# Graph neural network layer with edge attention, gated update and neighbour aggregation

A Trainium2 kernel in raw Bass, and a series of changes to it. Each change is traced through the code, then its result is given.

With N = 100000 nodes the kernel has G = T = 196 groups of GN = 512 rows and T2 = 98 pairs of edge columns. Phase a turns and projects edge rows and writes normalised node rows to h_tab; phase b1 turns each pair of edge columns from o3 through PSUM bank 1 of pt, copies it to SBUF and multiplies it with r_o, and gates and normalises the result, which is scattered into h_tab. Phase b2 gathers h_tab rows on the GpSimd queue, weights them into agg and sums runs of them, while phases d2 and c compute the output rows. Each engine runs its own instruction stream, and counting semaphores such as os_b1, t_b1, oT_b1, mm_b1 and pre_b1 hand slots from one engine to the next. DMA slots use one semaphore per slot, raised by 16 for each transfer.

## The inputs

The reference program's inputs, by name, type and shape:

~~~text
x: float32 [100000, 128]
src: int32 [25000]
dst: int32 [25000]
edge_attr_50: float32 [25000, 50]
edge_weight: float32 [25000]
L0_gnn_W_n2m: float32 [128, 64]
L0_gnn_W_edge: float32 [50, 64]
L0_gnn_W_q: float32 [64, 64]
L0_gnn_b_q: float32 [64]
L0_gnn_W_k: float32 [64, 64]
L0_gnn_b_k: float32 [64]
L0_gnn_W_v: float32 [64, 64]
L0_gnn_b_v: float32 [64]
L0_gnn_W_e: float32 [64, 64]
L0_gnn_W_skip: float32 [64, 64]
L0_gnn_b_skip: float32 [64]
L0_gnn_W_beta: float32 [192, 1]
L0_gnn_W_m2n: float32 [64, 128]
L1_gnn_w1: float32 [128, 128]
L1_gnn_w2: float32 [128, 128]
L1_gnn_b: float32 [128]
~~~

## The kernel

This version passes the check below. Parts that the changes do not touch are left out, as marked.

~~~python
from contextlib import ExitStack
import concourse.bass as bass
from concourse import mybir
F32 = mybir.dt.float32
BF16 = mybir.dt.bfloat16
I32 = mybir.dt.int32
ALU = mybir.AluOpType
ACT = mybir.ActivationFunctionType
AX_X = mybir.AxisListType.X
P = 128
D = 128
DM = 64
R = 50
H = 4
C = DM // H
NJ = 4
GN = NJ * P
U = 4
EPS = 1e-5
TOP = 88.0
FAR = 1e38
NZ = 3
NP = 1
QSCALE = 1.0 / C ** 0.5
def wait(eng, sem, value):
    if not (isinstance(value, int) and value <= 0):
        eng.wait_ge(sem, value)
def live(k, lag, n):
    return not isinstance(k, int) or 0 <= k - lag < n
def back(k, u, it, lag):
    return k - lag, (u - lag) % U, it + (u - lag) // U
def uses(n, slot):
    return -(-(n - slot) // U)
def run_steps(eng, n, lag, step):
    first, whole = max(1, -(-lag // U)), (n - 1) // U
    for k in range(first * U):
        step(k, k % U, k // U)
    with eng.Fori(first, whole) as it:
        for u in range(U):
            step(it * U + u, u, it)
    for k in range(whole * U, n + lag):
        step(k, k % U, k // U)
def gnn_kernel(nc, x, xT, src, dst, ea, eaT, ew, w_n2mT, w_edgeT, w_q, b_q, w_k, b_k, w_v, b_v,
               w_e, w_skip, b_skip, w_beta, w_m2n, w_1, w_2, b_1, out):
    N = x.shape[0]
    E = src.shape[1]
    T = -(-E // (P * U)) * U
    EP = P * T
    G = -(-N // (GN * U)) * U
    assert G == T and G * GN - N < GN and EP - E < T
    VLAST = T - (EP - E)
    T2 = T // 2
    T4 = T // NJ
    G1 = T2 // 2
    GC = G1 + 8
    UV = 12
    h_tab = nc.dram_tensor("h_tab", (N, D), F32, kind="Internal").ap()
    h_two = nc.dram_tensor("h_two", (GC * GN, D), F32, kind="Internal").ap()
    hd_scr = nc.dram_tensor("hd_scr", (T2, P, 2 * D), F32, kind="Internal").ap()
    dst_tab = nc.dram_tensor("dst_s", (EP + 2, 1), I32, kind="Internal").ap()
    ea_s = nc.dram_tensor("ea_s", (EP, R), F32, kind="Internal").ap()
    ea_t = ea_s.rearrange("(p t) r -> p t r", p=P)
    eaT_s = nc.dram_tensor("eaT_s", (T2, R, 2 * P), F32, kind="Internal").ap()
    src_tab = nc.dram_tensor("src_s", (E, 1), I32, kind="Internal").ap()
    ew_tab = nc.dram_tensor("ew_s", (E, 1), F32, kind="Internal").ap()
    dst_s, src_s, ew_s = (tab.rearrange("n a -> a n") for tab in (dst_tab, src_tab, ew_tab))
    with ExitStack() as ctx:
        def sb(name, shape, dt=F32):
            return ctx.enter_context(nc.sbuf_tensor(name, shape, dt))
        def sem(name):
            return ctx.enter_context(nc.semaphore(name))
        pt = ctx.enter_context(nc.psum_tensor("pt", [P, 2, 512], F32))
        pk = ctx.enter_context(nc.psum_tensor("pk", [P, 2, 512], F32))
        pd = ctx.enter_context(nc.psum_tensor("pd", [P, 2, NJ, 256], F32))
# ... lines 75 to 82 left out
        def scan_part(first, n):
            return scan_buf[:, H * first:H * (first + n)].rearrange("p (h t) -> p h t", h=H)
# ... lines 85 to 97 left out
        ring_b = sb("ring_b", [P, U, D])
        pair = sb("pair", [P, 2, 2 * D])
        carg = pair[:, 0, 0:D]
        ea_in = sb("ea_in", [P, 1, R])
        q_sb = sb("q_sb", [P, 2, DM])
        prod = sb("prod", [P, 2, DM])
        o3 = sb("o3", [P, 2, 2 * DM])
        xg = sb("xg", [P, U, GN])
        hd_own = sb("hd_own", [P, 2 * D])
        hd2 = [ring_a[:, 0:2, :].rearrange("p a f -> p (a f)"), ring_a[:, 2:4, :].rearrange("p a f -> p (a f)"),
               ring_b[:, 2:4, :].rearrange("p a f -> p (a f)"), hd_own[:, :]]
        stats_b = sb("stats_b", [P, U, 2, 3])
        lv_b = sb("lv_b", [P, U, 2])
        rs_b = sb("rs_b", [P, U, 2])
        nb_b = sb("nb_b", [P, U, 2])
        xgT = scan_buf[:, 0:U * GN].rearrange("p (u n) -> p u n", u=U)
        hpre = sb("hpre", [P, U, GN])
        hpre_b = scan_buf[:, 2 * GN:4 * GN].rearrange("p (u n) -> p u n", u=U)
        hout_own = sb("hout", [P, 2, GN])
# ... lines 117 to 126 left out
        def rs_of(ju, i):
            return rs[:, ju, i // 2, i % 2:i % 2 + 1]
        def nb_of(ju, i):
            return nb[:, ju, i // 2, i % 2:i % 2 + 1]
        def mean_of(ju, i):
            return stats[:, ju, i // 2, i % 2, 1:2]
# ... lines 133 to 166 left out
        CH = EP // 8
# ... lines 168 to 183 left out
        S = {n: sem(n) for n in (
            "w_in", "fill_e", "pad_in", "ea_cp", "z_cp", "edge_in", "edge_in2", "padded", "id0", "id1", "fills", "gp_fill", "wprod", "wcopy",
            "rows", "r_o", "rows_in", "dsteps", "issued", "drops", "drop_in", "checked", "ordered",
            "g_all", "g_iota", "g_rank", "ranked", "g_one", "g_ea", "g_out", "g_back", "g_turn",
            "t_a", "xsT_a", "kv_a", "q_a", "v_a", "pr_a", "al_a",
            "mm_d1", "cl_d1", "em_d1", "ep_d1", "be_d1", "pre_d1", "bn_d1", "lv_d1", "rs_d1", "nb_d1", "na_d1",
            "sc", "sc_pe", "sc_act",
            "os_b1", "t_b1", "oT_b1", "mm_b1", "cl_b1", "em_b1", "xb_b1", "ep_b1", "be_b1", "pre_b1", "bn_b1",
            "lv_b1", "rs_b1", "h_b1", "na_b1",
            "h_cp", "agg_b2", "run_b2", "t_d2", "hT_d2", "mm_d2", "u_d2", "bn_d2", "lv_d2", "rs_d2", "out_d2", "na_d2",
            "ag_c", "t_c", "tc_c", "mm_c", "u_c", "bn_c", "lv_c", "rs_c", "z_c")}
        ring = {n: [sem(f"{n}{u}") for u in range(U)] for n in (
            "xs_in", "xd_in", "ea_in", "xg_in", "xgT_in", "h_st",
            "hd_st", "h_sc", "hs_in", "hg_in", "z_st", "hd_in", "z_sc")}
        last = T // U * 16
        n0 = N - GN
        def node0(g):
            return n0 if isinstance(g, int) and g == G - 1 else g * GN
        def rows_of(tab, g):
            b = node0(g)
            if isinstance(b, int):
                return tab[b:b + GN, :].rearrange("(p j) f -> p (j f)", j=NJ)
            return tab[bass.ds(b, GN), :].rearrange("(p j) f -> p (j f)", j=NJ)
        def store_group(eng, tab, st, j, ju):
            if isinstance(j, int) and j == G - 1:
                for q in range(U):
                    eng.wait_ge(ring[st][q], last - (16 if q == ju else 0))
            eng.dma_start(rows_of(tab, j), hout[ju]).then_inc(ring[st][ju], 16)
        val_row = val[:, :, :, :].rearrange("p h c t -> p (h c t)")
        hv_in = [sem(f"hv_in{i}") for i in range(UV)]
        def h_rows(g):
            if g < G1:
                return xg[:, g % U, :]
            i = (g - G1) % UV
            return val_row[:, i * GN:(i + 1) * GN]
        def h_sem(g):
            return ring["hg_in"][g % U] if g < G1 else hv_in[(g - G1) % UV]
        def h_uses(g):
            return 16 * (g // U + 1) if g < G1 else 16 * ((g - G1) // UV + 1)
        def bank_of(g):
            return (g - G1 + 1) % 2 if g >= G1 else 0
        block = ctx.enter_context(nc.Block())
        @block.sync
        def _(sp):
# ... lines 228 to 239 left out
            sp.dma_start(ew_t[0:P - 1, :], ew[0:1, 0:(P - 1) * T].rearrange("a (p t) -> (a p) t", t=T))\
                .then_inc(S["edge_in"], 16)
            sp.dma_start(ew_t[P - 1:P, 0:VLAST], ew[0:1, (P - 1) * T:E]).then_inc(S["edge_in"], 16)
            sp.wait_ge(S["drops"], 1)
            sp.dma_start(drop_row, drop_p).then_inc(S["drop_in"], 16)
            sp.wait_ge(S["rows"], 1)
            for i in range(3):
                sp.dma_start(bias3[i:i + 1, :], brow_b[0:1, i, :]).then_inc(S["rows_in"], 16)
            sp.wait_ge(S["r_o"], 1)
            sp.dma_start(r_o[DM:P, 1, :], r_o[0:DM, 0, :]).then_inc(S["rows_in"], 16)
            sp.wait_ge(S["ea_cp"], 16)
            sp.wait_ge(S["ordered"], 1)
            def step_a(k, u, it):
                if live(k, 0, T):
                    if u % 2 == 0:
                        wait(sp, S["kv_a"], k - 2)
                        sp.dma_start(pair[0:R, u // 2, :], eaT_s[k // 2, :, :] if isinstance(k, int)
                                     else eaT_s[bass.ds(it * 2 + u // 2, 1), :, :].rearrange("a r n -> (a r) n"))\
                            .then_inc(ring["ea_in"][u // 2], 16)
                    wait(sp, S["pre_d1"], k - U + 1)
                    sp.dma_start(xg[:, u, :], rows_of(x, k)).then_inc(ring["xg_in"][u], 16)
                    wait(sp, S["mm_d1"], k - U + 1)
                    sp.dma_start(xgT[:, u, :], xT[k, :, :] if isinstance(k, int)
                                 else xT[bass.ds(k, 1), :, :].rearrange("a p n -> (a p) n"))\
                        .then_inc(ring["xgT_in"][u], 16)
                if live(k, 2 * U, T):
                    j, ju, _ = back(k, u, it, 2 * U)
                    wait(sp, S["na_d1"], j + 1)
                    store_group(sp, h_tab, "h_st", j, ju)
            run_steps(sp, T, 2 * U, step_a)
            for q in range(U):
                sp.wait_ge(ring["h_st"][q], last)
            def load_h(g):
                if U <= g < G1:
                    sp.wait_ge(S["u_d2"], g - U + 1)
                elif g >= G1 + UV:
                    sp.wait_ge(S["u_d2"], g - UV + 1)
                if g == G1:
                    sp.wait_ge(S["os_b1"], T2)
                if g == GC:
                    for q in range(U):
                        sp.wait_ge(ring["h_sc"][q], 32 * uses(T2, q))
                sp.dma_start(h_rows(g), rows_of(h_two if g < GC else h_tab, g)).then_inc(h_sem(g), 16)
            for g in range(GC):
                sp.dma_start(rows_of(h_two, g), rows_of(h_tab, g)).then_inc(S["h_cp"], 16)
            sp.wait_ge(S["h_cp"], 16 * GC)
            sp.wait_ge(S["mm_d1"], G)
# ... lines 287 to 289 left out
            for s in range(T2 + 5):
                j, g = s - 5, s // 2 + 2
                if j >= 0:
                    sp.wait_ge(S["h_b1"], j + 1)
                    sp.wait_ge(S["na_b1"], j + 1)
                    sp.dma_start(hd_scr[j, :, :], hd2[j % U]).then_inc(ring["hd_st"][j % U], 16)
                if s % 2 == 1 and U <= g < G1:
                    load_h(g)
# ... lines 298 to 312 left out
        def _(gp):
# ... lines 314 to 376 left out
            for k in range(T):
# ... lines 378 to 380 left out
                gp.indirect_dma_start(out=ring_a[:, u, :], out_offset=None, in_=x[:, :],
                                      in_offset=bass.IndirectOffsetOnAxis(ap=gidx[:, k, 0:1], axis=0))\
                    .then_inc(ring["xs_in"][u], 16)
                gp.indirect_dma_start(out=ring_b[:, u, :], out_offset=None, in_=x[:, :],
                                      in_offset=bass.IndirectOffsetOnAxis(ap=gidx[:, k, 1:2], axis=0))\
                    .then_inc(ring["xd_in"][u], 16)
            for q in range(U):
                gp.wait_ge(ring["h_st"][q], last)
            gp.wait_ge(S["h_cp"], 16 * GC)
            for k in range(T2):
# ... lines 391 to 393 left out
                for i in range(2):
                    gp.indirect_dma_start(out=h_tab[:, :],
                                          out_offset=bass.IndirectOffsetOnAxis(ap=sidx[:, 2 * k + i:2 * k + i + 1], axis=0),
                                          in_=hd2[u][:, i * D:(i + 1) * D], in_offset=None, bounds_check=top_row,
                                          oob_is_err=False).then_inc(ring["h_sc"][u], 16)
            for q in range(U):
                gp.wait_ge(ring["h_sc"][q], 32 * uses(T2, q))
            gp.wait_ge(S["t_a"], T)
            gp.wait_ge(S["mm_b1"], T2)
            for q in range(U):
                gp.wait_ge(ring["hd_st"][q], 16 * uses(T2, q))
            for k in range(T + 3):
                if k < T:
                    u = k % U
                    if k >= U:
                        gp.wait_ge(S["agg_b2"], k - U + 1)
                    gp.indirect_dma_start(out=ring_a[:, u, :], out_offset=None, in_=h_tab[:, :],
                                          in_offset=bass.IndirectOffsetOnAxis(ap=gidx[:, k, 0:1], axis=0))\
                        .then_inc(ring["hs_in"][u], 16)
                j = k - 3
                if j >= 0:
                    gp.wait_ge(ring["hs_in"][j % U], 16 * (j // U + 1))
                    gp.tensor_tensor(agg[:, j, :], ring_a[:, j % U, :], ew_t[:, j:j + 1].to_broadcast([P, D]),
                                     ALU.mult).then_inc(S["agg_b2"], 1)
            for q in range(U):
                gp.wait_ge(ring["z_st"][q], last)
                gp.wait_ge(ring["hs_in"][q], last)
            for k in range(T):
                q, i = k // NJ, k % NJ
                if i == 0:
                    gp.wait_ge(S["z_c"], q + 1)
                gp.indirect_dma_start(out=out[:, :],
                                      out_offset=bass.IndirectOffsetOnAxis(ap=sidx[:, k:k + 1], axis=0),
                                      in_=hout[q % U][:, i * D:(i + 1) * D], in_offset=None, bounds_check=top_row,
                                      oob_is_err=False).then_inc(ring["z_sc"][q % U], 16)
        @block.tensor
        def _(pe):
            pe.wait_ge(S["w_in"], 16 * 16)
            pe.matmul(pk[:, 0, 0:3 * DM], n2mT, kvq_w, start=True, stop=True).then_inc(S["wprod"], 1)
            pe.matmul(pk[0:R, 1, 0:DM], edgeT, e_w, start=True, stop=True).then_inc(S["wprod"], 1)
            pe.matmul(pt[0:DM, 0, 0:P], skip_w, n2mT, start=True, stop=True).then_inc(S["wprod"], 1)
            pe.wait_ge(S["wcopy"], 2)
            pe.matmul(pt[:, 1, 0:D + 1], wnsT, r_c[:, :], start=True, stop=True).then_inc(S["wprod"], 1)
            pe.matmul(pd[0:1, 0, 0, 0:D + 1], bskip, r_c[:, :], start=True, stop=True).then_inc(S["wprod"], 1)
            pe.wait_ge(S["wcopy"], 5)
            pe.wait_ge(S["rows_in"], 4 * 16)
            pe.wait_ge(S["id1"], 1)
            for k in range(T + 1):
                if k > 0:
                    j = k - 1
                    pe.wait_ge(S["xsT_a"], j + 1)
                    pe.wait_ge(ring["ea_in"][j // 2 % 2], 16 * (j // 4 + 1))
                    if j > 1:
                        pe.wait_ge(S["v_a"], j - 1)
# ... lines 448 to 453 left out
                if k < T:
# ... lines 455 to 459 left out
                    pe.transpose(pt[:, u % 2, 0:P], ring_b[:, u, :], ident[:, :])
                    pe.transpose(pt[:, u % 2, P:2 * P], ring_a[:, u, :], ident[:, :]).then_inc(S["t_a"], 1)
                    pe.wait_ge(ring["xgT_in"][u], 16 * (k // U + 1))
                    if k > 1:
                        pe.wait_ge(S["pre_d1"], k - 1)
                    for b in range(2):
                        pe.matmul(pd[:, u % 2, 2 * b:2 * b + 2, 0:D + 1], ones3[:, :], bias_x2,
                                  start=True, stop=False)
                        for j in (2 * b, 2 * b + 1):
                            mm = pe.matmul(pd[:, u % 2, j, 0:D + 1], xgT[:, u, j * P:(j + 1) * P], w_sx[:, 0:D + 1],
                                           start=False, stop=j % 2 == 1)
                    mm.then_inc(S["mm_d1"], 1)
            pe.wait_ge(S["sc"], 1)
            pe.transpose(pt[0:H, 0, 0:P], sum_a[:, 0:H], ident[:, :])
            pe.transpose(pt[0:H, 0, P:2 * P], sum_b[:, 0:H], ident[:, :]).then_inc(S["sc_pe"], 1)
            pe.wait_ge(S["sc"], 2)
            pe.transpose(pt[:, 1, 0:H], cumT[0:H, 0:P], ident[0:H, 0:H]).then_inc(S["sc_pe"], 1)
            pe.wait_ge(S["sc"], 4)
            pe.transpose(pt[0:DM + H, 0, 0:P], sum_a[:, 0:DM + H], ident[:, :])
            pe.transpose(pt[0:DM + H, 0, P:2 * P], sum_b[:, 0:DM + H], ident[:, :]).then_inc(S["sc_pe"], 1)
            pe.wait_ge(S["sc"], 5)
            pe.transpose(pt[:, 1, 0:DM + H], cumT[0:DM + H, 0:P], ident[0:DM + H, 0:DM + H]).then_inc(S["sc_pe"], 1)
            pe.wait_ge(S["sc"], 6)
            def b1_turn(k):
                pe.wait_ge(S["os_b1"], k + 1)
                if k > 0:
                    pe.wait_ge(S["oT_b1"], k)
                pe.transpose(pt[:, 1, 0:P], o3[:, k % 2, :], ident[:, :]).then_inc(S["t_b1"], 1)
            def b1_product(j):
                pe.wait_ge(S["oT_b1"], j + 1)
                if j > 1:
                    pe.wait_ge(S["pre_b1"], j - 1)
                for i in range(2):
                    o = pd_bank[:, j % 2, i, 0:2 * D + 1]
                    pe.matmul(o, ones3[:, :], bias3[:, 0:2 * D + 1], start=True, stop=False)
                    pe.matmul(o, xdT_all[:, 2 * j + i, :], w_sx[:, :], start=False, stop=False)
                    mm = pe.matmul(o, ring_b[:, j % 2, :], r_o[:, i, :], start=False, stop=True)
                mm.then_inc(S["mm_b1"], 1)
            def d2_turn(g):
                pe.wait_ge(h_sem(g), h_uses(g))
                if g == G1:
                    pe.wait_ge(S["oT_b1"], T2)
                elif 0 < g <= G1 + 1:
                    pe.wait_ge(S["hT_d2"], g if g < G1 else g - 1)
                elif g > 0:
                    pe.wait_ge(S["hT_d2"], g - 1)
                for i in range(NJ):
                    mm = pe.transpose(pt[:, bank_of(g), i * P:(i + 1) * P], h_rows(g)[:, i * D:(i + 1) * D], ident[:, :])
                mm.then_inc(S["t_d2"], 1)
            def d2_product(g):
                pe.wait_ge(S["hT_d2"], g + 1)
                if g > 1:
                    pe.wait_ge(S["u_d2"], g - 1)
                pe.matmul(pk[:, g % 2, :].rearrange("p (j f) -> p j f", j=NJ), ones3[:, :], bias_z4,
                          start=True, stop=False)
                for i in range(NJ):
                    mm = pe.matmul(pk[:, g % 2, i * D:(i + 1) * D], xgT[:, g % 2, i * P:(i + 1) * P],
                                   w1_sb[:, :], start=False, stop=i == NJ - 1)
                mm.then_inc(S["mm_d2"], 1)
            b1_turn(0)
            for s in range(T2):
                if s + 1 < T2:
                    b1_turn(s + 1)
                b1_product(s)
                if s % 2 == 0:
                    d2_turn(s // 2)
                    if s > 0:
                        d2_product(s // 2 - 1)
            for g in range(G1, G + 1):
                if g < G:
                    d2_turn(g)
                d2_product(g - 1)
            pe.wait_ge(S["u_d2"], G)
            pe.wait_ge(S["sc"], 7)
            pe.transpose(pt[:, 0, 0:P], sum_a, ident[:, :])
            pe.transpose(pt[:, 0, P:2 * P], sum_b, ident[:, :]).then_inc(S["sc_pe"], 1)
            pe.wait_ge(S["sc"], 8)
            pe.transpose(pt[:, 1, 0:D], cumT[:, 0:P], ident[:, :]).then_inc(S["sc_pe"], 1)
            for k in range(T4 + 1):
                if k < T4:
                    u = k % 2
                    pe.wait_ge(ring["hd_in"][k % U], 16 * (k // U + 1))
                    if k > 1:
                        pe.wait_ge(S["tc_c"], k - 1)
                    for i in range(NJ):
                        pe.transpose(pd_bank[:, u, 0, i * P:(i + 1) * P], xg[:, k % U, i * D:(i + 1) * D], ident[:, :])
                    pe.wait_ge(S["ag_c"], k + 1)
                    for i in range(NJ):
                        mm = pe.transpose(pd_bank[:, u, 1, i * P:(i + 1) * P], agg[:, NJ * k + i, :], ident[:, :])
                    mm.then_inc(S["t_c"], 1)
                if k > 0:
                    j = k - 1
                    pe.wait_ge(S["tc_c"], j + 1)
                    if j > 1:
                        pe.wait_ge(S["u_c"], j - 1)
                    pe.matmul(pk[:, j % 2, :].rearrange("p (j f) -> p j f", j=NJ), ones3[:, :], bias_z4,
                              start=True, stop=False)
                    for i in range(NJ):
                        o = pk[:, j % 2, i * D:(i + 1) * D]
                        pe.matmul(o, xgT[:, j % 2, i * P:(i + 1) * P], w1_sb[:, :], start=False, stop=False)
                        mm = pe.matmul(o, xgT[:, 2 + j % 2, i * P:(i + 1) * P], w2_sb[:, :], start=False,
                                       stop=i == NJ - 1)
                    mm.then_inc(S["mm_c"], 1)
        def inv_std(act, spread, per, log_v, r, mv_sem, lv_sem, rs_sem, j):
            wait(act, mv_sem, j + 1)
            act.activation(log_v, spread, ACT.Ln, bias=eps_c[:, 0:1], scale=per).then_inc(lv_sem, 1)
            wait(act, lv_sem, j + 1)
            act.activation(r, log_v, ACT.Exp, scale=-0.5).then_inc(rs_sem, 1)
        def exp_minus(act, e, logit, cl_sem, em_sem, j):
            act.activation(e, logit, ACT.Relu, bias=top_c[:, 0:1]).then_inc(cl_sem, 1)
            wait(act, cl_sem, j + 1)
            act.activation(e, e, ACT.Exp, bias=top_c[:, 0:1], scale=-1.0).then_inc(em_sem, 1)
        eps_c = sb("eps_c", [P, 1])
        top_c = sb("top_c", [P, 1])
        @block.scalar
        def _(act):
# ... lines 576 to 600 left out
            def scale_rows(ju, n, first=0):
                for i in range(first, n):
                    ins = act.activation(hout[ju][:, i * D:(i + 1) * D], hpre[:, ju, i * D:(i + 1) * D],
                                         ACT.Identity, bias=nb_of(ju, i), scale=rs_of(ju, i))
                return ins
            act.wait_ge(S["z_cp"], 16)
            def step_a(k, u, it):
                if live(k, 1, T):
# ... lines 609 to 612 left out
                    vo = val[:, :, :, j] if isinstance(j, int) else \
                        val[:, :, :, bass.ds(j, 1)].rearrange("p h c a -> p h (c a)")
                    act.activation(vo, kv, ACT.Copy).then_inc(S["v_a"], 1)
                    act.activation(q_sb[:, ju % 2, :], pk[:, ju % 2, 2 * DM:3 * DM], ACT.Copy).then_inc(S["q_a"], 1)
                if live(k, 0, T):
                    wait(act, S["t_a"], k + 1)
                    wait(act, S["kv_a"], k)
                    act.activation((xT_two[:, k:k + 2, :] if isinstance(k, int) else xT_two[:, bass.ds(k, 2), :])
                                   .rearrange("p a n -> p (a n)"), pt[:, u % 2, 0:2 * P], ACT.Copy)\
                        .then_inc(S["xsT_a"], 1)
                    wait(act, S["mm_d1"], k + 1)
                    wait(act, S["pre_d1"], k - 1)
                    exp_minus(act, em[:, u % 2, :], pd[:, u % 2, :, D], S["cl_d1"], S["em_d1"], k)
                if live(k, 3, T):
                    g, gu, itg = back(k, u, it, 3)
                    wait(act, S["nb_d1"], g + 1)
                    wait(act, ring["h_st"][gu], 16 * itg)
                    scale_rows(gu, NJ - 1)
                if live(k, 1, T):
                    wait(act, S["bn_d1"], j + 1)
                    act.activation(lv[:, ju, :, :], stats[:, ju, :, :, 2], ACT.Ln, bias=eps_c[:, 0:1], scale=1.0 / D)\
                        .then_inc(S["lv_d1"], 1)
                if live(k, 3, T):
                    scale_rows(gu, NJ, NJ - 1).then_inc(S["na_d1"], 1)
                if live(k, 1, T):
                    wait(act, S["lv_d1"], j + 1)
                    act.activation(rs[:, ju, :, :], lv[:, ju, :, :], ACT.Exp, scale=-0.5).then_inc(S["rs_d1"], 1)
            run_steps(act, T, 3, step_a)
            act.wait_ge(S["sc"], 3)
            act.activation(decay[:, :, :], decay[:, :, :], ACT.Exp).then_inc(S["sc_act"], 1)
            act.activation(alpha[:, :, :], alpha[:, :, :], ACT.Exp).then_inc(S["sc_act"], 1)
            def b1_evict(k):
                act.wait_ge(S["t_b1"], k + 1)
                if k > 1:
                    act.wait_ge(S["mm_b1"], k - 1)
                act.activation(ring_b[:, k % 2, :], pt[:, 1, 0:P], ACT.Copy).then_inc(S["oT_b1"], 1)
            def b1_gate(j):
                act.wait_ge(S["mm_b1"], j + 1)
                if j > 1:
                    act.wait_ge(S["pre_b1"], j - 1)
                exp_minus(act, em[:, j % 2, 0:2], pd_bank[:, j % 2, :, D], S["cl_b1"], S["em_b1"], j)
                act.activation(pair[:, j % 2, :].rearrange("p (i f) -> p i f", i=2),
                               pd_bank[:, j % 2, :, D + 1:2 * D + 1], ACT.Copy).then_inc(S["xb_b1"], 1)
            def b1_rows(j):
                ju = j % U
                act.wait_ge(S["h_b1"], j + 1)
                if j >= U:
                    act.wait_ge(ring["h_sc"][ju], 32 * (j // U))
                    act.wait_ge(ring["hd_st"][ju], 16 * (j // U))
                for i in range(NP):
                    ins = act.activation(hd2[ju][:, i * D:(i + 1) * D], hpre_b[:, ju, i * D:(i + 1) * D],
                                         ACT.Identity, bias=nb_b[:, ju, i:i + 1], scale=rs_b[:, ju, i:i + 1])
                ins.then_inc(S["na_b1"], 1)
            def d2_evict(g):
                act.wait_ge(S["t_d2"], g + 1)
                if g > 1:
                    act.wait_ge(S["mm_d2"], g - 1)
                act.activation(xgT[:, g % 2, :], pt[:, bank_of(g), :], ACT.Copy).then_inc(S["hT_d2"], 1)
            def d2_rows(g):
                act.wait_ge(S["out_d2"], g + 1)
                if g >= U:
                    act.wait_ge(ring["z_st"][g % U], 16 * (g // U))
                scale_rows(g % U, NZ).then_inc(S["na_d2"], 1)
            def d2_store(g):
                act.wait_ge(S["na_d2"], g + 1)
                store_group(act, out, "z_st", g, g % U)
            def d2_spread(g):
                inv_std(act, stats[:, g % U, :, :, 2], 1.0 / D, lv[:, g % U, :, :], rs[:, g % U, :, :],
                        S["bn_d2"], S["lv_d2"], S["rs_d2"], g)
            act.wait_ge(S["sc"], 6)
            b1_evict(0)
            for s in range(T2 + 3):
                if s + 1 < T2:
                    b1_evict(s + 1)
                if s < T2:
                    b1_gate(s)
                if 0 <= s - 3:
                    b1_rows(s - 3)
                if 0 <= s - 1 < T2:
                    j = s - 1
                    inv_std(act, stats_b[:, j % U, :, 2], 1.0 / D, lv_b[:, j % U, :], rs_b[:, j % U, :],
                            S["bn_b1"], S["lv_b1"], S["rs_b1"], j)
                g = s // 2
                if s < T2 and s % 2 == 0:
                    d2_evict(g)
                    if g >= 4:
                        d2_rows(g - 4)
                    if g >= 5:
                        d2_store(g - 5)
# ... lines 702 to 724 left out
        def _(dve):
            chain = [0]
            s_ch = sem("chain")
            def link(ins):
                chain[0] += 1
                ins.then_inc(s_ch, 1)
                dve.wait_ge(s_ch, chain[0])
# ... lines 732 to 812 left out
            def pair_stats(ju, pairs):
                for i in range(pairs):
                    two = hpre[:, ju, 2 * i * D:2 * (i + 1) * D].rearrange("p (j f) -> p f j", j=2)
                    ins = dve.bn_stats(stats[:, ju, i, :, :].rearrange("p j s -> p (j s)"), two)
                return ins
            def neg_mean(ju, pairs):
                return dve.scalar_tensor_tensor(out=nb[:, ju, 0:pairs, :], in0=stats[:, ju, 0:pairs, :, 1],
                                                scalar=-1.0, in1=rs[:, ju, 0:pairs, :], op0=ALU.mult, op1=ALU.mult)
            def normalise(to, pieces, ju, n, first=0):
                for i in range(first, n):
                    ins = dve.tensor_scalar(to(i), pieces(i), mean_of(ju, i), rs_of(ju, i),
                                            ALU.subtract, ALU.mult)
                return ins
# ... lines 826 to 910 left out
            dve.tensor_tensor_scan(cumT[0:DM + H, 1:P + 1], keepT[0:DM + H, :], pt[0:DM + H, 0, 0:P], 0.0,
                                   ALU.mult, ALU.add).then_inc(S["sc"], 1)
            dve.wait_ge(S["sc_pe"], 4)
            link(dve.tensor_copy(carn[:, :], pt[:, 1, 0:DM + H]))
# ... lines 915 to 921 left out
                    ins = dve.scalar_tensor_tensor(out=val[:, h, c, :], in0=cdec[:, h, :],
                                                   scalar=carn[:, h * C + c:h * C + c + 1], in1=val[:, h, c, :],
                                                   op0=ALU.mult, op1=ALU.add)
            ins.then_inc(S["sc"], 1)
            dve.wait_ge(S["sc"], 6)
            dve.tensor_tensor_scan(psame[:, :], same[:, :], ones_t[:, :], 1.0, ALU.mult, ALU.mult)
            def b1_gather_o(k):
                if k > 1:
                    dve.wait_ge(S["t_b1"], k - 1)
                dve.tensor_tensor(o3[:, k % 2, :].rearrange("p (i h c) -> p h c i", i=2, h=H),
                                  val[:, :, :, 2 * k:2 * k + 2],
                                  alpha[:, :, 2 * k:2 * k + 2].rearrange("p h (a i) -> p h a i", a=1)
                                  .to_broadcast([P, H, C, 2]), ALU.mult).then_inc(S["os_b1"], 1)
            def b1_mix(j):
                ju = j % U
                dve.wait_ge(S["em_b1"], j + 1)
                dve.tensor_scalar(ep[:, j % 2, 0:2], em[:, j % 2, 0:2], 1.0, None, ALU.add).then_inc(S["ep_b1"], 1)
                dve.wait_ge(S["ep_b1"], j + 1)
                dve.reciprocal(beta[:, j % 2, 0:2], ep[:, j % 2, 0:2]).then_inc(S["be_b1"], 1)
                dve.wait_ge(S["xb_b1"], j + 1)
                if j >= U:
                    dve.wait_ge(S["h_b1"], j - U + 1)
                    dve.wait_ge(S["na_b1"], j - U + 1)
                dve.wait_ge(S["be_b1"], j + 1)
                for i in range(2):
                    ins = dve.scalar_tensor_tensor(out=hpre_b[:, ju, i * D:(i + 1) * D], in0=pd_bank[:, j % 2, i, 0:D],
                                                   scalar=beta[:, j % 2, i:i + 1],
                                                   in1=pair[:, j % 2, i * D:(i + 1) * D], op0=ALU.mult, op1=ALU.add)
                ins.then_inc(S["pre_b1"], 1)
                dve.wait_ge(S["pre_b1"], j + 1)
                dve.bn_stats(stats_b[:, ju, :, :].rearrange("p j s -> p (j s)"),
                             hpre_b[:, ju, :].rearrange("p (j f) -> p f j", j=2)).then_inc(S["bn_b1"], 1)
            def b1_rows(j):
                ju = j % U
                dve.wait_ge(S["rs_b1"], j + 1)
                dve.scalar_tensor_tensor(out=nb_b[:, ju, :], in0=stats_b[:, ju, :, 1], scalar=-1.0, in1=rs_b[:, ju, :],
                                         op0=ALU.mult, op1=ALU.mult)
                if j >= U:
                    dve.wait_ge(ring["h_sc"][ju], 32 * (j // U))
                    dve.wait_ge(ring["hd_st"][ju], 16 * (j // U))
                for i in range(NP, 2):
                    ins = dve.tensor_scalar(hd2[ju][:, i * D:(i + 1) * D], hpre_b[:, ju, i * D:(i + 1) * D],
                                            stats_b[:, ju, i, 1:2], rs_b[:, ju, i:i + 1], ALU.subtract, ALU.mult)
                ins.then_inc(S["h_b1"], 1)
            def run_sum(t):
                dve.wait_ge(S["agg_b2"], t + 1)
                if t > 1:
                    dve.wait_ge(S["run_b2"], t - 1)
                if t > 0:
                    dve.scalar_tensor_tensor(out=agg[:, t, :], in0=agg[:, t - 1, :], scalar=same[:, t:t + 1],
                                             in1=agg[:, t, :], op0=ALU.mult, op1=ALU.add).then_inc(S["run_b2"], 1)
            def d2_relu(j):
                ju = j % U
                if j >= U:
                    dve.wait_ge(S["out_d2"], j - U + 1)
                    dve.wait_ge(S["na_d2"], j - U + 1)
                dve.wait_ge(S["mm_d2"], j + 1)
                dve.wait_ge(h_sem(j), h_uses(j))
                dve.scalar_tensor_tensor(out=hpre[:, ju, :], in0=pk[:, j % 2, :], scalar=0.0, in1=h_rows(j),
                                         op0=ALU.max, op1=ALU.add).then_inc(S["u_d2"], 1)
            def d2_rows(g):
                gu = g % U
                dve.wait_ge(S["rs_d2"], g + 1)
                neg_mean(gu, NJ // 2)
                if g >= U:
                    dve.wait_ge(ring["z_st"][gu], 16 * (g // U))
                normalise(lambda i: hout[gu][:, i * D:(i + 1) * D],
                          lambda i: hpre[:, gu, i * D:(i + 1) * D], gu, NJ, NZ).then_inc(S["out_d2"], 1)
            def d2_stats(j):
                dve.wait_ge(S["u_d2"], j + 1)
                pair_stats(j % U, NJ // 2).then_inc(S["bn_d2"], 1)
            b1_gather_o(0)
            b1_gather_o(1)
            for s in range(T2 + 2):
                if s + 2 < T2:
                    b1_gather_o(s + 2)
                if 0 <= s - 1 < T2:
                    b1_mix(s - 1)
                if 0 <= s - 2:
                    b1_rows(s - 2)
                g = s // 2
                if s < T2 and s % 2 == 0 and g >= 2:
                    d2_stats(g - 2)
                elif s < T2 and s % 2 == 1:
                    if g >= 1:
                        d2_relu(g - 1)
                    if g >= 3:
                        d2_rows(g - 3)
            d2_stats(G1 - 2)
# ... lines 1011 to 1026 left out
            dve.tensor_copy(sum_a, agg[:, T - 1, :])
            dve.tensor_copy(sum_b, psame[:, T - 1:T].to_broadcast([P, D])).then_inc(S["sc"], 1)
            dve.wait_ge(S["sc_pe"], 5)
            dve.memset(cumT[:, 0:1], 0.0)
# ... lines 1031 to 1061 left out
_OUT = ((100000, 128), "float32")
def kernel(**inputs):
# ... lines 1064 to 1089 left out
    args = {k: nc.dram_tensor(f"in_{k}", v.shape, _mybir.dt.from_np(v.dtype), kind="ExternalInput").ap()
            for k, v in arrays.items()}
    out = nc.dram_tensor("out_z", _OUT[0], _mybir.dt.from_np(_np.dtype(_OUT[1])), kind="ExternalOutput").ap()
# ... lines 1093 to 1096 left out
~~~

## The check

Each version is built for the chip and then run in the instruction-level simulator with its race detector on. The run must end, and the outputs must be finite and agree with the reference within bounds. A version can fail by a data race (a PSUM bank conflict among them), a semaphore race, a deadlock, NaN or inf, wrong values, a read of memory that it has not written, or a refusal by the build. The simulator fills memory that was never written with NaN and refuses most reads of bytes that still belong to an earlier tile.

## Change 1, to the kernel above

This one passes the check and is taken as given; a later change starts from it.

~~~diff
--- before.py
+++ after.py
@@ -54,6 +54,7 @@
     G1 = T2 // 2
     GC = G1 + 8
     UV = 12
+    WARM = 9
     h_tab = nc.dram_tensor("h_tab", (N, D), F32, kind="Internal").ap()
     h_two = nc.dram_tensor("h_two", (GC * GN, D), F32, kind="Internal").ap()
     hd_scr = nc.dram_tensor("hd_scr", (T2, P, 2 * D), F32, kind="Internal").ap()
@@ -104,6 +105,8 @@
         o3 = sb("o3", [P, 2, 2 * DM])
         xg = sb("xg", [P, U, GN])
         hd_own = sb("hd_own", [P, 2 * D])
+        oT_own = sb("oT_own", [P, P])
+        oT = [ring_b[:, 0, :], ring_b[:, 1, :], oT_own[:, :]]
         hd2 = [ring_a[:, 0:2, :].rearrange("p a f -> p (a f)"), ring_a[:, 2:4, :].rearrange("p a f -> p (a f)"),
                ring_b[:, 2:4, :].rearrange("p a f -> p (a f)"), hd_own[:, :]]
         stats_b = sb("stats_b", [P, U, 2, 3])
@@ -193,9 +196,13 @@
             "h_cp", "agg_b2", "run_b2", "t_d2", "hT_d2", "mm_d2", "u_d2", "bn_d2", "lv_d2", "rs_d2", "out_d2", "na_d2",
             "ag_c", "t_c", "tc_c", "mm_c", "u_c", "bn_c", "lv_c", "rs_c", "z_c")}
         ring = {n: [sem(f"{n}{u}") for u in range(U)] for n in (
-            "xs_in", "xd_in", "ea_in", "xg_in", "xgT_in", "h_st",
-            "hd_st", "h_sc", "hs_in", "hg_in", "z_st", "hd_in", "z_sc")}
+            "xs_in", "xd_in", "xg_in", "xgT_in", "h_st",
+            "hd_st", "h_sc", "hg_in", "z_st", "hd_in", "z_sc")}
         last = T // U * 16
+        ring["ea_in"] = [sem(f"ea_in{i}") for i in range(2)]
+        UG = U + 2
+        GL = U
+        hs_in = [sem(f"hs_in{i}") for i in range(UG)]
         n0 = N - GN
         def node0(g):
             return n0 if isinstance(g, int) and g == G - 1 else g * GN
@@ -262,11 +269,7 @@
                     sp.dma_start(xgT[:, u, :], xT[k, :, :] if isinstance(k, int)
                                  else xT[bass.ds(k, 1), :, :].rearrange("a p n -> (a p) n"))\
                         .then_inc(ring["xgT_in"][u], 16)
-                if live(k, 2 * U, T):
-                    j, ju, _ = back(k, u, it, 2 * U)
-                    wait(sp, S["na_d1"], j + 1)
-                    store_group(sp, h_tab, "h_st", j, ju)
-            run_steps(sp, T, 2 * U, step_a)
+            run_steps(sp, T, 0, step_a)
             for q in range(U):
                 sp.wait_ge(ring["h_st"][q], last)
             def load_h(g):
@@ -402,22 +405,20 @@
             gp.wait_ge(S["mm_b1"], T2)
             for q in range(U):
                 gp.wait_ge(ring["hd_st"][q], 16 * uses(T2, q))
-            for k in range(T + 3):
+            for k in range(T + GL):
                 if k < T:
-                    u = k % U
-                    if k >= U:
-                        gp.wait_ge(S["agg_b2"], k - U + 1)
-                    gp.indirect_dma_start(out=ring_a[:, u, :], out_offset=None, in_=h_tab[:, :],
+                    if k >= UG:
+                        gp.wait_ge(S["agg_b2"], k - UG + 1)
+                    gp.indirect_dma_start(out=agg[:, k, :], out_offset=None, in_=h_tab[:, :],
                                           in_offset=bass.IndirectOffsetOnAxis(ap=gidx[:, k, 0:1], axis=0))\
-                        .then_inc(ring["hs_in"][u], 16)
-                j = k - 3
+                        .then_inc(hs_in[k % UG], 16)
+                j = k - GL
                 if j >= 0:
-                    gp.wait_ge(ring["hs_in"][j % U], 16 * (j // U + 1))
-                    gp.tensor_tensor(agg[:, j, :], ring_a[:, j % U, :], ew_t[:, j:j + 1].to_broadcast([P, D]),
+                    gp.wait_ge(hs_in[j % UG], 16 * (j // UG + 1))
+                    gp.tensor_tensor(agg[:, j, :], agg[:, j, :], ew_t[:, j:j + 1].to_broadcast([P, D]),
                                      ALU.mult).then_inc(S["agg_b2"], 1)
             for q in range(U):
                 gp.wait_ge(ring["z_st"][q], last)
-                gp.wait_ge(ring["hs_in"][q], last)
             for k in range(T):
                 q, i = k // NJ, k % NJ
                 if i == 0:
@@ -493,7 +494,7 @@
                     o = pd_bank[:, j % 2, i, 0:2 * D + 1]
                     pe.matmul(o, ones3[:, :], bias3[:, 0:2 * D + 1], start=True, stop=False)
                     pe.matmul(o, xdT_all[:, 2 * j + i, :], w_sx[:, :], start=False, stop=False)
-                    mm = pe.matmul(o, ring_b[:, j % 2, :], r_o[:, i, :], start=False, stop=True)
+                    mm = pe.matmul(o, oT[j % 3], r_o[:, i, :], start=False, stop=True)
                 mm.then_inc(S["mm_b1"], 1)
             def d2_turn(g):
                 pe.wait_ge(h_sem(g), h_uses(g))
@@ -517,10 +518,11 @@
                                    w1_sb[:, :], start=False, stop=i == NJ - 1)
                 mm.then_inc(S["mm_d2"], 1)
             b1_turn(0)
+            b1_turn(1)
             for s in range(T2):
-                if s + 1 < T2:
-                    b1_turn(s + 1)
                 b1_product(s)
+                if s + 2 < T2:
+                    b1_turn(s + 2)
                 if s % 2 == 0:
                     d2_turn(s // 2)
                     if s > 0:
@@ -543,6 +545,9 @@
                         pe.wait_ge(S["tc_c"], k - 1)
                     for i in range(NJ):
                         pe.transpose(pd_bank[:, u, 0, i * P:(i + 1) * P], xg[:, k % U, i * D:(i + 1) * D], ident[:, :])
+                    for _ in range(WARM):
+                        pe.matmul(pt[:, 0, :].rearrange("p (j f) -> p j f", j=NJ), ones3[:, :], bias_z4,
+                                  start=True, stop=True)
                     pe.wait_ge(S["ag_c"], k + 1)
                     for i in range(NJ):
                         mm = pe.transpose(pd_bank[:, u, 1, i * P:(i + 1) * P], agg[:, NJ * k + i, :], ident[:, :])
@@ -637,15 +642,19 @@
                 if live(k, 1, T):
                     wait(act, S["lv_d1"], j + 1)
                     act.activation(rs[:, ju, :, :], lv[:, ju, :, :], ACT.Exp, scale=-0.5).then_inc(S["rs_d1"], 1)
-            run_steps(act, T, 3, step_a)
+                if live(k, 4, T):
+                    g, gu, _ = back(k, u, it, 4)
+                    wait(act, S["na_d1"], g + 1)
+                    store_group(act, h_tab, "h_st", g, gu)
+            run_steps(act, T, 4, step_a)
             act.wait_ge(S["sc"], 3)
             act.activation(decay[:, :, :], decay[:, :, :], ACT.Exp).then_inc(S["sc_act"], 1)
             act.activation(alpha[:, :, :], alpha[:, :, :], ACT.Exp).then_inc(S["sc_act"], 1)
             def b1_evict(k):
                 act.wait_ge(S["t_b1"], k + 1)
-                if k > 1:
-                    act.wait_ge(S["mm_b1"], k - 1)
-                act.activation(ring_b[:, k % 2, :], pt[:, 1, 0:P], ACT.Copy).then_inc(S["oT_b1"], 1)
+                if k > 2:
+                    act.wait_ge(S["mm_b1"], k - 2)
+                act.activation(oT[k % 3], pt[:, 1, 0:P], ACT.Copy).then_inc(S["oT_b1"], 1)
             def b1_gate(j):
                 act.wait_ge(S["mm_b1"], j + 1)
                 if j > 1:
~~~

## Change 2, on top of change 1

~~~diff
--- before.py
+++ after.py
@@ -518,11 +518,10 @@
                                    w1_sb[:, :], start=False, stop=i == NJ - 1)
                 mm.then_inc(S["mm_d2"], 1)
             b1_turn(0)
-            b1_turn(1)
             for s in range(T2):
+                if s + 1 < T2:
+                    b1_turn(s + 1)
                 b1_product(s)
-                if s + 2 < T2:
-                    b1_turn(s + 2)
                 if s % 2 == 0:
                     d2_turn(s // 2)
                     if s > 0:
@@ -690,11 +689,12 @@
                         S["bn_d2"], S["lv_d2"], S["rs_d2"], g)
             act.wait_ge(S["sc"], 6)
             b1_evict(0)
+            b1_evict(1)
             for s in range(T2 + 3):
-                if s + 1 < T2:
-                    b1_evict(s + 1)
                 if s < T2:
                     b1_gate(s)
+                if s + 2 < T2:
+                    b1_evict(s + 2)
                 if 0 <= s - 3:
                     b1_rows(s - 3)
                 if 0 <= s - 1 < T2:
@@ -999,11 +999,11 @@
             def d2_stats(j):
                 dve.wait_ge(S["u_d2"], j + 1)
                 pair_stats(j % U, NJ // 2).then_inc(S["bn_d2"], 1)
-            b1_gather_o(0)
-            b1_gather_o(1)
+            for s in range(3):
+                b1_gather_o(s)
             for s in range(T2 + 2):
-                if s + 2 < T2:
-                    b1_gather_o(s + 2)
+                if s + 3 < T2:
+                    b1_gather_o(s + 3)
                 if 0 <= s - 1 < T2:
                     b1_mix(s - 1)
                 if 0 <= s - 2:
~~~

The tensor engine again issues b1_turn(s + 1) before b1_product(s), while the scalar engine evicts two steps ahead after b1_gate(s) and the vector engine gathers three steps ahead. Two things are to be checked: whether b1_evict(s + 2) can get its t_b1 count without a circular wait, and whether each o3 slot has been transposed before b1_gather_o(s + 3) rewrites it.

b1_evict(s + 2) waits for t_b1 >= s + 3, raised by b1_turn(s + 2), the first item of tensor trip s + 1. That turn needs os_b1 >= s + 3, from the gather that opens vector trip s - 1, and oT_b1 >= s + 2, from b1_evict(s + 1) in scalar trip s - 1. Ahead of it tensor trip s must issue b1_product(s), which needs oT_b1 >= s + 1 and pre_b1 >= s - 1; the latter is b1_mix(s - 2) in vector trip s - 1, fed by b1_gate(s - 2). From that turn on every link leads to an earlier trip, so there is no circle. At the start b1_evict(1) needs b1_turn(1), which precedes b1_product(0) and asks only for os_b1 >= 2 and oT_b1 >= 1. The wait mm_b1 >= s covers b1_product(s - 1), the last reader of oT[(s + 2) % 3].

b1_gather_o(k) with k = s + 3 rewrites o3[:, k % 2, :], last read by b1_turn(k - 2). Its wait is t_b1 >= k - 1, which counts turns 0 to k - 2. Turn s + 1 opens tensor trip s and needs the gather of vector trip s - 2 and b1_evict(s) of scalar trip s - 2, so this wait is met too.

Verdict: it passes the check.

Result: the version passed the check.

## Change 3, on top of change 2

~~~diff
--- before.py
+++ after.py
@@ -518,9 +518,10 @@
                                    w1_sb[:, :], start=False, stop=i == NJ - 1)
                 mm.then_inc(S["mm_d2"], 1)
             b1_turn(0)
+            b1_turn(1)
             for s in range(T2):
-                if s + 1 < T2:
-                    b1_turn(s + 1)
+                if s + 2 < T2:
+                    b1_turn(s + 2)
                 b1_product(s)
                 if s % 2 == 0:
                     d2_turn(s // 2)
~~~

The tensor engine issues b1_turn(0) and b1_turn(1) before the loop and then b1_turn(s + 2) ahead of b1_product(s). Two things are to be checked: whether the oT_b1 count that b1_turn(s + 2) awaits can arrive before b1_product(s) is issued, and whether pt[:, 1, 0:P] is rewritten only after b1_evict(s + 1) has read it.

b1_turn(s + 2) waits for oT_b1 >= s + 2, the increment of b1_evict(s + 1). For s = 0 that is b1_evict(1), which the scalar engine issues ahead of its loop behind t_b1 >= 2, and both early turns supply the count. For s >= 1 it sits in scalar trip s - 1 behind b1_gate(s - 1). That gate needs mm_b1 >= s, from b1_product(s - 1), and the eviction needs t_b1 >= s + 2, from b1_turn(s + 1); the tensor engine issues both in trip s - 1. Nothing on this path needs b1_product(s). The turn's os_b1 >= s + 3 comes from b1_gather_o(s + 2), which opens vector trip s - 1 and asks for t_b1 >= s + 1, the turn of index s.

pt[:, 1, 0:P] is written by every turn and read by every eviction. An eviction raises oT_b1 when its copy is complete, so oT_b1 >= s + 2 means evictions 0 to s + 1 have read the columns before b1_turn(s + 2) writes them. b1_evict(s + 2) then fills oT[(s + 2) % 3] behind mm_b1 >= s, so its last reader, b1_product(s - 1), is done.

Verdict: it passes the check.

Result: the version passed the check.

## Change 4, on top of change 2

~~~diff
--- before.py
+++ after.py
@@ -518,9 +518,10 @@
                                    w1_sb[:, :], start=False, stop=i == NJ - 1)
                 mm.then_inc(S["mm_d2"], 1)
             b1_turn(0)
+            b1_turn(1)
             for s in range(T2):
-                if s + 1 < T2:
-                    b1_turn(s + 1)
+                if s + 2 < T2:
+                    b1_turn(s + 2)
                 b1_product(s)
                 if s % 2 == 0:
                     d2_turn(s // 2)
@@ -653,7 +654,7 @@
                 act.wait_ge(S["t_b1"], k + 1)
                 if k > 2:
                     act.wait_ge(S["mm_b1"], k - 2)
-                act.activation(oT[k % 3], pt[:, 1, 0:P], ACT.Copy).then_inc(S["oT_b1"], 1)
+                act.activation(oT[k % 3], pt[:, 1, k % 2 * P:(k % 2 + 1) * P], ACT.Copy).then_inc(S["oT_b1"], 1)
             def b1_gate(j):
                 act.wait_ge(S["mm_b1"], j + 1)
                 if j > 1:
~~~

The tensor engine issues b1_turn(s + 2) ahead of b1_product(s), and b1_evict reads the 128-column slice of pt bank 1 selected by k % 2. Two things are to be checked: whether the columns that b1_evict(k) reads are those that b1_turn(k) writes, and whether the oT_b1 wait in b1_turn(s + 2) can be met before b1_product(s) is issued.

b1_turn(k) writes pt[:, 1, 0:P] for every k. b1_evict(k) now reads `pt[:, 1, k % 2 * P:(k % 2 + 1) * P]`: columns 0 to 127 for even k, and columns 128 to 255 for odd k. No turn writes columns 128 to 255. That slice was filled in phase a, where `pe.transpose(pt[:, u % 2, P:2 * P], ring_a[:, u, :], ident[:, :])` ran at every odd u, so it holds finite transposed node rows and a read of it meets no unwritten memory. For k = 1, 3, ..., 97, which is 49 of the 98 pairs, oT[k % 3] receives those columns in place of the turned o3, and b1_product(k) multiplies them with r_o. The gated rows go through hd2 into h_tab, and out is computed from h_tab.

The waits still hold. b1_turn(s + 2) needs oT_b1 >= s + 2 from b1_evict(s + 1), which follows b1_gate(s - 1) and needs b1_product(s - 1) and b1_turn(s + 1), both from tensor trip s - 1. That same wait keeps turn and eviction apart on the bank. The kernel ends without a race, and half of the edge pairs carry wrong values.

Verdict: it gives wrong values.

Result: the version gave wrong values.

~~~text
output 0 (100000, 128): relative error 4.469e-01 (under 2e-2 is asked for); farthest at (97807, 89): -4.025757789611816 for 2.20885968208313
~~~
